# A change to a kernel

A Trainium2 kernel in raw Bass. Each change is traced through the code before it is run; then its result is given, and at the end why.

## The inputs

The reference program's inputs, by name, type and shape:

~~~text
L0_attn_x: float32 [2, 1024, 256]
L0_attn_Wq: float32 [256, 2048]
L0_attn_Wk: float32 [256, 512]
L0_attn_Wv: float32 [256, 512]
L0_attn_Wo: float32 [2048, 256]
L0_attn_head_scale: float32 [1, 16, 1, 1]
L0_ffn_gamma: float32 [256]
L0_ffn_beta: float32 [256]
L0_ffn_mu: float32 [256, 16, 128]
L0_ffn_scale: float32 [1]
L0_ffn_W1: float32 [16, 256, 64]
L0_ffn_b1: float32 [16, 64]
L0_ffn_W2: float32 [16, 64, 256]
L0_ffn_b2: float32 [16, 256]
~~~

## The kernel

This version passes the check below. Parts that the changes do not touch are left out, as marked.

~~~python
from collections import Counter
from contextlib import ExitStack
import concourse.bass as bass
import numpy as np
from concourse import mybir
F32 = mybir.dt.float32
F32R = mybir.dt.float32r
BF16 = mybir.dt.bfloat16
ALU = mybir.AluOpType
ACT = mybir.ActivationFunctionType
AX_X = mybir.AxisListType.X
P = 128
BANK = 512
LN_EPS = 1e-5
L2_EPS = 1e-12
HIDDEN = -(2.0 ** 120)
PARTS = ((0, 0), (0, 1), (1, 0))
def plan_attention(sequences, heads, groups):
    plan, deferred, later = [], [], []
    total, share = sequences * heads, heads // groups
    tiles = [(w, p) for w in range(4) for p in range(w + 1)]
    flow = [(H, w, p) for H in range(total) for w, p in tiles]
    def settle():
        plan.extend(deferred)
        deferred[:] = later
        later.clear()
    def weights(who, n):
        plan.append((f"load_q{n % 2}" if who == "q" else f"load_{who}", n))
        if who == "k":
            plan.append(("scale_k", n))
        plan.extend([("weights_hi", who, n), ("weights_lo", who, n)])
    def out_weights(H):
        plan.extend([(kind, H) for kind in ("load_o", "scale_out", "out_hi", "out_lo")])
    def rope(who, n):
        plan.append(("project", who, n))
        deferred.extend([(kind, who, n) for kind in ("take", "swap", "times_cos", "times_sin", "rope_add")])
    def split_rope(who, n):
        plan.extend([("rope_hi", who, n), ("rope_lo", who, n)])
    def top(H, i):
        plan.extend([("scores", H, i), ("max", H, i)])
        deferred.append(("exp", H, i))
    def weigh(H, w, p):
        plan.append(("weigh", H, w, p))
        if p == w:
            deferred.extend([("invert", H, w), ("mixed_hi", H, w), ("mixed_lo", H, w)])
    def output(H, w):
        plan.extend([("output", H, w), ("add_output", H, w)])
    def turn_x(b, c):
        plan.extend([("turn_x", b, c), ("xT_hi", b, c), ("xT_lo", b, c)])
# ... lines 50 to 67 left out
    for step, (H, w, p) in enumerate(flow):
        n = step % len(tiles)
        following, ahead = H + 1 < total, H + 2 < total
# ... lines 71 to 114 left out
def attention(nc, y_sb, kept_1, mu_loaded, mu_d, x_d, wq_d, wk_d, wv_d, wo_d, head_scale_d, cos_d, sin_d, ident_d, hidden_d):
    B, N, D = x_d.shape
    DH = P
    HEADS = wq_d.shape[1] // DH
    GROUPS = wk_d.shape[1] // DH
    SHARE = HEADS // GROUPS
    TILES = N // P
    KT = D // P
    SCALE = DH ** -0.5
    PAIR = 2 * P
    assert TILES == 8 and KT == 2
    plan = plan_attention(B, HEADS, GROUPS)
    kinds, at = {}, {}
    for item in plan:
        at[item] = kinds.get(item[0], 0)
        kinds[item[0]] = at[item] + 1
    def count(kind, *which):
        return at[(kind, *which)] + 1
    HELD = 3
    QUERIES = 2
    BANKS = {"turn_x": 2, "project": 2, "turn_v": 2, "output": 1}
    def banks_of(item):
        return (2 if item[2] >= 4 else 1) if item[0] == "scores" else BANKS[item[0]]
    ring_at, ring_before, held, place = {}, {}, {}, 0
    for item in plan:
# ... lines 140 to 153 left out
    with ExitStack() as ctx:
        def sb(name, shape, dt=F32):
            return ctx.enter_context(nc.sbuf_tensor(name, shape, dt))
        def psum(name, shape, dt=F32):
            return ctx.enter_context(nc.psum_tensor(name, shape, dt))
        def sem(name):
            return ctx.enter_context(nc.semaphore(name))
# ... lines 161 to 182 left out
        hidden = sb("hidden", [P, P])
        hidden_b = sb("hidden_b", [P, P], BF16)
        head_scale = sb("head_scale", [P, HEADS])
        unit = sb("unit", [P, 2])
# ... lines 187 to 192 left out
        done = {kind: sem(f"{kind}_done") for kind in kinds}
# ... lines 194 to 196 left out
        def wait_stage(engine, kind, *which):
            if (kind, *which) in at:
                engine.wait_ge(done[kind], count(kind, *which))
        def ring_cols(item, start, width):
            lo = ring_at[item] * BANK + start
            return ring[:, lo:lo + width]
        def sequence(who, n):
            return n // (HEADS if who == "q" else GROUPS)
        def columns(who, n):
            first = n % (HEADS if who == "q" else GROUPS) * DH
            return slice(first, first + DH)
        def column(one, like):
            return one.rearrange("p (a b) -> p a b", b=1).broadcast_to(list(like.shape))
        def width_of(w, p):
            return 3 * P if p == w else 4 * P
# ... lines 212 to 249 left out
        def _(pe):
            pe.wait_ge(consts_ready, 2)
            def free_ring(item):
                for kind, *which in ring_before[item]:
                    if kind == "turn_x":
                        pe.wait_ge(done["xT_lo"], count("xT_lo", *which))
                    if kind == "project":
                        pe.wait_ge(done["take"], count("take", *which))
                    if kind == "turn_v":
                        pe.wait_ge(done["v_lo"], count("v_lo", *which))
                    if kind == "scores":
                        pe.wait_ge(done["exp"], count("exp", *which))
                    if kind == "output":
                        pe.wait_ge(done["add_output"], count("add_output", *which))
            for item in plan:
# ... lines 265 to 293 left out
                if kind == "scores":
                    H, i = which
                    G = H // SHARE
# ... lines 297 to 456 left out
                        last = nc.vector.scalar_tensor_tensor(y_row, ring_cols(("output", H, w), t * D, D), inv_sum[:, H % 2, i:i + 1],
                                                              y_row, ALU.mult, ALU.add)
                    last.then_inc(done[kind], 1)
        @block.gpsimd
        def _(pool):
# ... lines 462 to 465 left out
            for kind, *which in plan:
# ... lines 467 to 506 left out
                if kind == "times_cos":
                    pool.wait_ge(done["take"], count("take", who, n))
                    pool.wait_ge(tables_loaded, 3 * 16)
                    if order >= 2:
                        pool.wait_ge(done["rope_lo"], count("rope_lo", *ropes[order - 2]))
                    nc.gpsimd.tensor_tensor(part, taken[:, :], cos_sb[:, :], ALU.mult).then_inc(done[kind], 1)
                if kind == "times_sin":
                    pool.wait_ge(done["swap"], 32 * count("swap", who, n))
                    nc.gpsimd.tensor_tensor(rotated[:, :], rotated[:, :], sin_sb[:, :], ALU.mult).then_inc(done[kind], 1)
                if kind == "rope_add":
                    pool.wait_ge(done["times_cos"], count("times_cos", who, n))
                    pool.wait_ge(done["times_sin"], count("times_sin", who, n))
                    nc.gpsimd.tensor_tensor(part, part, rotated[:, :], ALU.add).then_inc(done[kind], 1)
                if kind == "rope_lo":
                    dst = kT[:, n % 2] if who == "k" else qT[:, n % QUERIES]
                    pool.wait_ge(done["rope_hi"], count("rope_hi", who, n))
                    nc.gpsimd.tensor_tensor(dst[:, 1, :], part, dst[:, 0, :].bitcast(F32), ALU.subtract).then_inc(done[kind], 1)
def plan_experts(sequences, experts, tiles):
    plan = []
    total, pairs = sequences * experts, tiles // 2
    add = plan.append
    def moments(b, ts):
        plan.extend([("stats", b, t) for t in ts])
    def deviations(b):
        plan.extend([(kind, b) for kind in ("vary", "std_1", "inv_1", "std_2", "inv_2")])
    def rows(which, b, j):
        if which == "a":
            plan.extend([("normal", b, j), ("gamma", b, which, j), ("affine", b, which, j), ("squares", b, j)])
        elif b:
            plan.extend([("gamma", b, which, j), ("affine", b, which, j)])
    def units(b, j):
        plan.extend([("unit", b, j), ("turn_unit", b, j), ("unit_hi", b, j), ("unit_lo", b, j)])
    def lengths(b):
        plan.extend([("length", b), ("inv_length", b)])
    def split_rows(b, j):
        plan.extend([("rows_hi", b, j), ("rows_lo", b, j)])
    def logits(g):
        plan.extend([("logits", g), ("top", g), ("exp", g), ("keep", g), ("run", g)])
    def turn(g):
        for half in range(2):
            plan.extend([("turn", g, half), ("turned_hi", g, half), ("turned_lo", g, half)])
    def weigh(v, k):
        plan.extend([("shift", v, k), ("weight", v, k), ("weight_hi", v, k), ("weight_lo", v, k)])
    def output(v, k):
        plan.extend([("output", v, k), ("slot_hi", v, k), ("slot_lo", v, k)])
    def spread(v, ts):
        for t in ts:
            plan.extend([("spread", v, t), ("combine", v, t)])
            if v % 4 == 3:
                plan.extend([("finish", v // 4, t), ("stats_3", v // 4, t)])
    add(("mu_hi", 0))
    add(("mu_lo", 0))
    moments(0, range(tiles))
    for i in range(4):
        plan.extend([("mu_squares", i), ("mu_sums", i)])
    deviations(0)
    plan.extend([("mu_norms",), ("mu_inv",)])
    for j in range(pairs):
        rows("a", 0, j)
    lengths(0)
    for j in range(pairs):
        units(0, j)
    logits(0)
    for j in range(pairs):
        split_rows(0, j)
    for i in range(1, 4):
        plan.extend([("mu_hi", i), ("mu_lo", i)])
    for s in range(total + 4):
        u, j = divmod(s, 4)
        v = u - 1
        live = s < total
        if j == 3 and live:
            plan.extend([("peaks", u, 0), ("peaks", u, 1), ("peak", u, 0), ("peak", u, 1)])
            if u % 4:
                plan.extend([("fade", u), ("faded", u)])
        if s and s - 1 < total:
            plan.extend([("gather", s - 1), ("gathered", s - 1)])
        if live:
            turn(s)
        if v >= 0:
            if j == 0:
                weigh(v, 0)
            if j == 1:
                output(v, 0)
                output(v, 1)
            if j == 2:
                spread(v, (0, 1))
            if j == 3:
                spread(v, (4, 5))
        if s and s - 1 < total:
            plan.extend([("turn_gathered", s - 1), ("take", s - 1)])
        if s + 1 < total:
            logits(s + 1)
        if v >= 0:
            if j == 0:
                weigh(v, 1)
                plan.extend([("hidden", v, 0), ("hidden", v, 1), ("gelu", v, 0), ("gelu", v, 1)])
                weigh(v, 2)
                weigh(v, 3)
            if j == 1:
                output(v, 2)
                output(v, 3)
            if j == 2:
                spread(v, (2, 3))
        if j == 3 and live:
            for half in range(2):
                plan.extend([("wide", u, half), ("widened_b" if half else "widened_a", u)])
        if v >= 0 and j == 3:
            spread(v, (6, 7))
            if v % 4 == 3:
                plan.extend([("std_3", v // 4), ("normal_3", v // 4)])
        if sequences > 1:
            if s in (1, 2, 3, 4):
                moments(1, (2 * (s - 1), 2 * (s - 1) + 1))
            if s == 5:
                deviations(1)
            if s in (6, 7, 8, 9):
                rows("a", 1, s - 6)
            if s == 10:
                lengths(1)
            if s == 13:
                rows("b", 1, 0)
                rows("b", 1, 1)
            if s == 14:
                for k in range(pairs):
                    units(1, k)
                    if k + 2 < pairs:
                        rows("b", 1, k + 2)
            if s == 15:
                rows("c", 1, 0)
                rows("c", 1, 1)
            if s == 16:
                for k in range(pairs):
                    split_rows(1, k)
                    if k + 2 < pairs:
                        rows("c", 1, k + 2)
    return plan
def soft_experts(nc, y_sb, kept_1, mu_loaded, gamma_d, beta_d, mu_d, scale_d, w1_d, b1_d, w2_d, b2_d, ident_d, out_d):
    B, N, D = out_d.shape
    _, E, S = mu_d.shape
    H = w1_d.shape[2]
    TILES = N // P
    KT = D // P
    ES = E * S
    UNIT = 4
    UNITS = B * E // UNIT
    PER = E // UNIT
    WIDE = D + 2
    assert S == P and KT == 2 and E == 16 and TILES == 8
    plan = plan_experts(B, E, TILES)
    kinds, at = {}, {}
    for item in plan:
        at[item] = kinds.get(item[0], 0)
        kinds[item[0]] = at[item] + 1
    def count(kind, *which):
        return at[(kind, *which)] + 1
    SMALL = ("gather", "turn_gathered", "hidden", "output")
    TURNED = ("turn", "turn_unit", "peaks", "wide")
    small_fills = [item for item in plan if item[0] in SMALL]
    small_at = {item: n for n, item in enumerate(small_fills)}
# ... lines 667 to 670 left out
    with ExitStack() as ctx:
        def sb(name, shape, dt=F32):
            return ctx.enter_context(nc.sbuf_tensor(f"ffn_{name}", shape, dt))
        def psum(name, shape, dt=F32):
            return ctx.enter_context(nc.psum_tensor(f"ffn_{name}", shape, dt))
        def sem(name):
            return ctx.enter_context(nc.semaphore(f"ffn_{name}"))
        mu = sb("mu", [P, 2, KT, ES], F32R)
        rowsT = sb("rowsT", [P, 2, KT, N], F32R)
        rows = sb("rows", [P, 2, TILES, D], F32R)
# ... lines 681 to 683 left out
        slots = sb("slots", [P, 2, UNIT, WIDE], F32R)
        dispatch = sb("dispatch", [P, 2, TILES, S], F32R)
        exps = sb("exps", [P, N])
        scaled = sb("scaled", [P, 2, D])
        gathered = sb("gathered", [P, KT, UNIT, S])
        hidden = sb("hidden_h", [P, UNIT, S])
        w1_sb = sb("w1_sb", [P, KT, UNIT, H])
        w2_sb = sb("w2_sb", [P, UNIT, D])
        run = sb("run", [P, N])
# ... lines 693 to 695 left out
        b1_sb = sb("b1_sb", [H, E])
        gamma = sb("gamma", [P, D])
# ... lines 698 to 705 left out
        inv_1 = sb("inv_1", [P, B, TILES])
        inv_2 = sb("inv_2", [P, B, TILES])
# ... lines 708 to 712 left out
        total = sb("total", [P, 2])
        inv_total = sb("inv_total", [P, 2])
        peak = sb("peak", [P, 2, TILES])
        fade = sb("fade", [P, 2, TILES])
# ... lines 717 to 719 left out
        small = psum("small", [P, 2, BANK])
        spread_ps = psum("spread", [P, 2, BANK])
        done = {kind: sem(f"{kind}_done") for kind in kinds}
# ... lines 723 to 726 left out
        squares = mixed[:, :, :].rearrange("p t d -> p (t d)")
        first_rows = kept_0[:, 2:4, :].rearrange("p k (t d) -> p (k t) d", d=D)
        first_units = kept_0[:, 0:2, :].rearrange("p k (t d) -> p (k t) d", d=D)
        def chunk(i):
            return slice(i * BANK, (i + 1) * BANK)
        def square_chunk(i):
            return squares[:, i % 2 * N:(i % 2 + 1) * N].rearrange("p (c n) -> p c n", c=KT)
        def y_row(b, t, n=1):
            return y_sb[:, b * TILES + t:b * TILES + t + n, :]
        def flat(tile):
            return tile.rearrange("p t d -> p (t d)")
        def rows_at(b, which, j):
            if b == 0:
                return first_rows[:, 2 * j:2 * j + 2, :]
            return later[:, later_at["gamma", b, which, j] % 2]
        def units_at(b, j):
            return first_units[:, 2 * j:2 * j + 2, :] if b == 0 else rows_at(b, "b", j)
        def small_at_item(item):
            return small[:, small_at[item] % 2, 0:D]
        def turned_at_item(item):
            return turned[:, turned_at[item] % 2, :]
        block = ctx.enter_context(nc.Block())
        @block.sync
        def _(sp):
            sp.dma_start(ident[:, :], ident_d).then_inc(consts_loaded, 16)
            sp.dma_start(gamma[:, :], gamma_d.rearrange("(a d) -> a d", a=1).broadcast_to([P, D])).then_inc(consts_loaded, 16)
            sp.dma_start(beta[:, :], beta_d.rearrange("(a d) -> a d", a=1).broadcast_to([P, D])).then_inc(consts_loaded, 16)
            sp.dma_start(scale[:, :], scale_d.rearrange("(a d) -> a d", a=1).broadcast_to([P, 1])).then_inc(consts_loaded, 16)
            sp.dma_start(b1_sb[:, :], b1_d.rearrange("e h -> h e"), allow_slow_non_contiguous=True).then_inc(consts_loaded, 16)
            def load_weights(v):
                e = v % PER * UNIT
                if v:
                    sp.wait_ge(done["hidden"], count("hidden", v - 1, 1))
                for c in range(KT):
                    sp.dma_start(w1_sb[:, c], w1_d[e:e + UNIT, c * P:(c + 1) * P, :].rearrange("e p h -> p e h")).then_inc(w1_loaded, 16)
                if v:
                    sp.wait_ge(done["output"], count("output", v - 1, UNIT - 1))
                sp.dma_start(w2_sb[0:H], w2_d[e:e + UNIT].rearrange("e h d -> h e d")).then_inc(w2_loaded, 16)
                sp.dma_start(w2_sb[H:H + 1], b2_d[e:e + UNIT].rearrange("(a e) d -> a e d", a=1)).then_inc(w2_loaded, 16)
            load_weights(0)
            for v in range(1, UNITS):
                load_weights(v)
                if v % PER == 2 and v > PER:
                    sp.wait_ge(done["normal_3"], v // PER)
                    sp.dma_start(out_d[v // PER - 1].rearrange("(t p) d -> p t d", p=P),
                                 y_sb[:, (v // PER - 1) * TILES:v // PER * TILES, :]).then_inc(stored, 16)
            sp.wait_ge(done["normal_3"], B)
            sp.dma_start(out_d[B - 1].rearrange("(t p) d -> p t d", p=P), y_sb[:, (B - 1) * TILES:B * TILES, :]).then_inc(stored, 16)
            sp.wait_ge(stored, 16 * B)
        @block.tensor
        def _(pe):
# ... lines 778 to 780 left out
            def free_small(item):
                n = small_at[item]
                if n >= 2:
                    kind, *which = small_fills[n - 2]
                    if kind == "gather":
                        pe.wait_ge(done["gathered"], count("gathered", *which))
                    if kind == "turn_gathered":
                        pe.wait_ge(done["take"], count("take", *which))
                    if kind == "hidden":
                        pe.wait_ge(done["gelu"], count("gelu", *which))
                    if kind == "output":
                        pe.wait_ge(done["slot_lo"], count("slot_lo", *which))
                else:
                    pe.wait_ge(done["mu_norms"], 1)
# ... lines 795 to 808 left out
            for item in plan:
# ... lines 810 to 843 left out
                if kind == "turn":
                    g, half = which
                    pe.wait_ge(done["exp"], g + 1)
                    free_turned(item)
                    for t in range(4):
# ... lines 849 to 851 left out
                if kind == "gather":
                    (g,) = which
                    pe.wait_ge(done["turned_lo"], count("turned_lo", g, 1))
                    if g % E == 0:
                        pe.wait_ge(done["rows_lo"], count("rows_lo", g // E, TILES // 2 - 1))
                    free_small(item)
                    for t in range(TILES):
                        for n, (a, m) in enumerate(PARTS):
                            last = nc.tensor.matmul(small_at_item(item), dispatch[:, a, t, :], rows[:, m, t, :],
                                                    start=t == 0 and n == 0, stop=t == TILES - 1 and n == 2)
                    last.then_inc(done[kind], 1)
                if kind == "turn_gathered":
                    (g,) = which
                    pe.wait_ge(done["gathered"], g + 1)
                    free_small(item)
                    for c in range(KT):
# ... lines 868 to 870 left out
                if kind == "hidden":
                    v, pair = which
                    pe.wait_ge(done["take"], count("take", v * UNIT + 2 * pair + 1))
                    pe.wait_ge(w1_loaded, (v + 1) * KT * 16)
                    free_small(item)
                    for k in range(2):
                        for c in range(KT):
                            last = nc.tensor.matmul(small_at_item(item)[0:H, k * S:(k + 1) * S], w1_sb[:, c, 2 * pair + k, :],
                                                    gathered[:, c, 2 * pair + k, :], start=c == 0, stop=c == KT - 1)
                    last.then_inc(done[kind], 1)
                if kind == "output":
                    v, k = which
                    pe.wait_ge(done["gelu"], count("gelu", v, k // 2))
                    pe.wait_ge(w2_loaded, (v + 1) * 32)
                    free_small(item)
                    nc.tensor.matmul(small_at_item(item), hidden[0:H + 1, k, :], w2_sb[0:H + 1, k, :], start=True, stop=True
                                     ).then_inc(done[kind], 1)
                if kind == "peaks":
                    v, half = which
                    pe.wait_ge(done["run"], (v + 1) * UNIT)
                    free_turned(item)
                    for t in range(4):
# ... lines 893 to 895 left out
                if kind == "wide":
                    v, half = which
                    pe.wait_ge(done["peak"], count("peak", v, half))
                    free_turned(item)
                    for t in range(4):
# ... lines 901 to 903 left out
                if kind == "spread":
                    v, t = which
                    if t == 0:
                        pe.wait_ge(done["weight_lo"], count("weight_lo", v, UNIT - 1))
                        pe.wait_ge(done["slot_lo"], count("slot_lo", v, UNIT - 1))
                        pe.wait_ge(slot_ones_ready, 2)
                    if count(kind, *which) > 2:
                        pe.wait_ge(done["combine"], count(kind, *which) - 2)
                    for k in range(UNIT):
                        for n, (a, m) in enumerate(PARTS):
# ... lines 914 to 917 left out
        def _(act):
            act.wait_ge(mu_loaded, 16)
            for item in plan:
# ... lines 921 to 990 left out
                if kind == "turned_hi":
                    g, half = which
                    act.wait_ge(done["turn"], count("turn", g, half))
                    if g:
                        act.wait_ge(done["gather"], g)
                    nc.scalar.activation(flat(dispatch[:, 0, 4 * half:4 * half + 4, :]), turned_at_item(("turn", g, half)), ACT.Copy
                                         ).then_inc(done[kind], 1)
                if kind == "take":
                    (g,) = which
                    v, k = divmod(g, UNIT)
                    act.wait_ge(done["turn_gathered"], g + 1)
                    if v:
                        act.wait_ge(done["hidden"], count("hidden", v - 1, k // 2))
                    nc.scalar.activation(gathered[:, :, k, :], small_at_item(("turn_gathered", g)).rearrange("p (c n) -> p c n", c=KT),
                                         ACT.Copy).then_inc(done[kind], 1)
                if kind == "gelu":
                    v, pair = which
                    act.wait_ge(done["hidden"], count("hidden", v, pair))
                    if v:
                        act.wait_ge(done["output"], count("output", v - 1, 2 * pair + 1))
                    for k in range(2):
                        e = v % PER * UNIT + 2 * pair + k
                        last = nc.scalar.activation(hidden[0:H, 2 * pair + k, :],
                                                    small_at_item(("hidden", v, pair))[0:H, k * S:(k + 1) * S], ACT.Gelu,
                                                    bias=b1_sb[:, e:e + 1])
                    last.then_inc(done[kind], 1)
                if kind == "slot_hi":
                    v, k = which
                    act.wait_ge(done["output"], count("output", v, k))
                    if v:
                        act.wait_ge(done["spread"], count("spread", v - 1, TILES - 1))
                    nc.scalar.activation(slots[:, 0, k, 0:D], small_at_item(("output", v, k)), ACT.Copy).then_inc(done[kind], 1)
                if kind == "faded":
                    (v,) = which
                    act.wait_ge(done["fade"], count("fade", v))
                    nc.scalar.activation(fade[:, v % 2, :], fade[:, v % 2, :], ACT.Exp).then_inc(done[kind], 1)
                if kind == "widened_a":
                    (v,) = which
                    act.wait_ge(done["wide"], count("wide", v, 0))
                    if v:
                        act.wait_ge(done["shift"], v * UNIT)
                    nc.scalar.activation(peak_wide[:, 0:BANK], turned_at_item(("wide", v, 0)), ACT.Copy).then_inc(done[kind], 1)
                if kind == "weight":
                    v, k = which
                    act.wait_ge(done["shift"], count("shift", v, k))
                    nc.scalar.activation(kept[v % 2][:, k, :], kept[v % 2][:, k, :], ACT.Exp).then_inc(done[kind], 1)
                if kind == "weight_hi":
# ... lines 1038 to 1043 left out
        def _(dve):
            steps = [0]
            def step(instruction):
                instruction.then_inc(dve_step, 1)
                steps[0] += 1
            def settle():
                dve.wait_ge(dve_step, steps[0])
# ... lines 1051 to 1054 left out
            def moments(source, b, t):
                step(nc.vector.bn_stats(bn[:, t % 2, :], source))
                settle()
                step(nc.vector.bn_aggr(mean_var[:, b, t, :], bn[:, t % 2, :]))
            def variances(b):
                return mean_var[:, b, :, 1:2].rearrange("p t a -> p (t a)")
            for item in plan:
# ... lines 1062 to 1125 left out
                    nc.vector.tensor_tensor(rowsT[:, 1, :, cols], turned_at_item(("turn_unit", b, j)).rearrange("p (c n) -> p c n", c=KT),
                                            rowsT[:, 0, :, cols].bitcast(F32), ALU.subtract).then_inc(done[kind], 1)
# ... lines 1128 to 1138 left out
                if kind == "run":
# ... lines 1140 to 1146 left out
                    else:
                        dve.wait_ge(done["run"], g)
                        nc.vector.tensor_tensor(run[:, :], run[:, :], one, ALU.max).then_inc(done[kind], 1)
                if kind == "turned_lo":
                    g, half = which
                    dve.wait_ge(done["turned_hi"], count("turned_hi", g, half))
                    nc.vector.tensor_tensor(flat(dispatch[:, 1, 4 * half:4 * half + 4, :]), turned_at_item(("turn", g, half)),
                                            flat(dispatch[:, 0, 4 * half:4 * half + 4, :]).bitcast(F32), ALU.subtract).then_inc(done[kind], 1)
                if kind == "gathered":
                    (g,) = which
                    dve.wait_ge(done["exp"], g + 1)
                    step(nc.vector.reciprocal(inv_total[:, g % 2:g % 2 + 1], total[:, g % 2:g % 2 + 1]))
                    settle()
                    dve.wait_ge(done["gather"], g + 1)
                    if g >= 2:
                        dve.wait_ge(done["turn_gathered"], g - 1)
                    nc.vector.tensor_scalar(scaled[:, g % 2, :], small_at_item(("gather", g)), inv_total[:, g % 2:g % 2 + 1], None, ALU.mult
                                            ).then_inc(done[kind], 1)
                if kind == "slot_lo":
                    v, k = which
                    dve.wait_ge(done["slot_hi"], count("slot_hi", v, k))
                    nc.vector.tensor_tensor(slots[:, 1, k, 0:D], small_at_item(("output", v, k)), slots[:, 0, k, 0:D].bitcast(F32),
                                            ALU.subtract).then_inc(done[kind], 1)
                if kind == "peak":
                    v, half = which
                    dve.wait_ge(done["peaks"], count("peaks", v, half))
                    if v >= 2:
                        dve.wait_ge(done["wide"], count("wide", v - 2, 1))
                    nc.vector.tensor_reduce(peak[:, v % 2, 4 * half:4 * half + 4],
                                            turned_at_item(("peaks", v, half)).rearrange("p (t s) -> p t s", s=P), AX_X, ALU.max
                                            ).then_inc(done[kind], 1)
                if kind == "fade":
                    (v,) = which
                    dve.wait_ge(done["peak"], 2 * v + 2)
                    if v >= 2:
                        dve.wait_ge(done["combine"], count("combine", v - 2, TILES - 1))
                    nc.vector.tensor_tensor(fade[:, v % 2, :], peak[:, 1 - v % 2, :], peak[:, v % 2, :], ALU.subtract).then_inc(done[kind], 1)
                if kind == "widened_b":
                    (v,) = which
# ... lines 1186 to 1188 left out
                    nc.vector.tensor_copy(peak_wide[:, BANK:N], turned_at_item(("wide", v, 1))).then_inc(done[kind], 1)
# ... lines 1190 to 1262 left out
_INS = ["L0_attn_x", "L0_attn_Wq", "L0_attn_Wk", "L0_attn_Wv", "L0_attn_Wo", "L0_attn_head_scale", "L0_ffn_gamma",
        "L0_ffn_beta", "L0_ffn_mu", "L0_ffn_scale", "L0_ffn_W1", "L0_ffn_b1", "L0_ffn_W2", "L0_ffn_b2"]
_OUTS = [((2, 1024, 256), "float32")]
def constants(positions, head, base=10000.0):
    powers = (np.arange(0, head, 2, dtype=np.float32) / np.float32(head)).astype(np.float64)
    inv_freq = (1.0 / np.power(base, powers)).astype(np.float32)
    angles = (inv_freq[:, None] * np.arange(positions, dtype=np.float32)[None, :]).astype(np.float64)
    cos, sin = np.cos(angles).astype(np.float32), np.sin(angles).astype(np.float32)
    later = np.arange(P)[None, :] > np.arange(P)[:, None]
    return {"const_cos": np.concatenate([cos, cos]), "const_sin": np.concatenate([-sin, sin]),
            "const_ident": np.eye(P, dtype=np.float32),
            "const_hidden": np.where(later, np.float32(HIDDEN), np.float32(0.0))}
def program(nc, x, wq, wk, wv, wo, head_scale, gamma, beta, mu, scale, w1, b1, w2, b2, cos, sin, ident, hidden, out):
    B, N, D = x.shape
    with (nc.sbuf_tensor("y_sb", [P, B * N // P, D], F32) as y_sb,
          nc.sbuf_tensor("kept_1", [P, 4, N], F32) as kept_1, nc.semaphore("mu_loaded") as mu_loaded):
        attention(nc, y_sb, kept_1, mu_loaded, mu, x, wq, wk, wv, wo, head_scale, cos, sin, ident, hidden)
        soft_experts(nc, y_sb, kept_1, mu_loaded, gamma, beta, mu, scale, w1, b1, w2, b2, ident, out)
def kernel(**inputs):
# ... lines 1282 to 1287 left out
    for name in _INS:
        a = _np.ascontiguousarray(inputs[name])
        arrays[f"in_{name}_dram"] = a
        args.append(nc.dram_tensor(f"in_{name}_dram", a.shape, _mybir.dt.from_np(a.dtype), kind="ExternalInput").ap())
    for name, a in constants(1024, 128).items():
        arrays[f"{name}_dram"] = a
        args.append(nc.dram_tensor(f"{name}_dram", a.shape, _mybir.dt.from_np(a.dtype), kind="ExternalInput").ap())
    for i, (shape, dtype) in enumerate(_OUTS):
        dt = _mybir.dt.from_np(_np.dtype(dtype))
        args.append(nc.dram_tensor(f"out_{i}_dram", shape, dt, kind="ExternalOutput").ap())
# ... lines 1298 to 1302 left out
~~~

## The check

Each version is built for the chip and then run in the instruction-level simulator with its race detector on. The run must end, and the outputs must be finite and agree with the reference within bounds. A version can fail by a data race, a semaphore race, a deadlock, NaN or inf, wrong values, a read of memory that it has not written, or a refusal by the build. The simulator fills memory that was never written with NaN and refuses most reads of bytes that still belong to an earlier tile. The race detector takes semaphore waits and drains, with what follows from them, as order. Queue order serves between TensorE's matmuls and transposes, except in the row-tile case below; on another engine it does not order a compute instruction's write after an earlier compute instruction's read, whatever the distance. It also counts as data races, when nothing orders them, two engines on one PSUM bank and 32-partition quadrant, reads included; two matmuls from different row tiles of one tiling mode into one bank and quadrant; and two Pool instructions in which different Q7 cores both read or both write the same 16 partitions, the cores being counted from each operand's start partition. A wait on an engine's compute instruction covers its earlier compute instructions. Most reads of SBUF or PSUM bytes last written under another tensor's name are refused, padding included.

## Change 1, to the kernel above

~~~diff
--- before.py
+++ after.py
@@ -524,122 +524,121 @@
 def plan_experts(sequences, experts, tiles):
     plan = []
     total, pairs = sequences * experts, tiles // 2
-    add = plan.append
+    units = total // 4
+    def put(*items):
+        plan.extend(items)
     def moments(b, ts):
-        plan.extend([("stats", b, t) for t in ts])
+        put(*[("stats", b, t) for t in ts])
     def deviations(b):
-        plan.extend([(kind, b) for kind in ("vary", "std_1", "inv_1", "std_2", "inv_2")])
-    def rows(which, b, j):
-        if which == "a":
-            plan.extend([("normal", b, j), ("gamma", b, which, j), ("affine", b, which, j), ("squares", b, j)])
-        elif b:
-            plan.extend([("gamma", b, which, j), ("affine", b, which, j)])
-    def units(b, j):
-        plan.extend([("unit", b, j), ("turn_unit", b, j), ("unit_hi", b, j), ("unit_lo", b, j)])
-    def lengths(b):
-        plan.extend([("length", b), ("inv_length", b)])
-    def split_rows(b, j):
-        plan.extend([("rows_hi", b, j), ("rows_lo", b, j)])
-    def logits(g):
-        plan.extend([("logits", g), ("top", g), ("exp", g), ("keep", g), ("run", g)])
-    def turn(g):
-        for half in range(2):
-            plan.extend([("turn", g, half), ("turned_hi", g, half), ("turned_lo", g, half)])
-    def weigh(v, k):
-        plan.extend([("shift", v, k), ("weight", v, k), ("weight_hi", v, k), ("weight_lo", v, k)])
-    def output(v, k):
-        plan.extend([("output", v, k), ("slot_hi", v, k), ("slot_lo", v, k)])
+        put(*[(kind, b) for kind in ("vary", "std_1", "inv_1", "std_2", "inv_2")])
+    def turn_unit(b, j):
+        put(("unit", b, j), ("turn_unit", b, j), ("unit_hi", b, j), ("unit_lo", b, j))
+    def output(v, pair):
+        put(("output", v, pair), ("slot_hi", v, pair), ("slot_lo", v, pair))
     def spread(v, ts):
-        for t in ts:
-            plan.extend([("spread", v, t), ("combine", v, t)])
-            if v % 4 == 3:
-                plan.extend([("finish", v // 4, t), ("stats_3", v // 4, t)])
-    add(("mu_hi", 0))
-    add(("mu_lo", 0))
+        if 0 <= v < units:
+            for t in ts:
+                put(("spread", v, t), ("combine", v, t))
+                if v % 4 == 3:
+                    put(("finish", v // 4, t), ("stats_3", v // 4, t))
+    def last_norm(b):
+        put(("std_3", b), ("normal_3", b))
+    def early(s):
+        if sequences == 1:
+            return
+        if s in (1, 2, 3, 4):
+            moments(1, (2 * s - 2, 2 * s - 1))
+        if s == 5:
+            deviations(1)
+        if s in (6, 7, 8, 9):
+            put(("normal", 1, s - 6), ("gamma", 1, "a", s - 6))
+        if s in (7, 8, 9, 10):
+            put(("affine", 1, "a", s - 7), ("squares", 1, s - 7))
+        if s == 11:
+            put(("length", 1), ("inv_length", 1), ("gamma", 1, "b", 0), ("gamma", 1, "b", 1))
+        if s == 13:
+            put(("affine", 1, "b", 0), ("affine", 1, "b", 1))
+        if s == 14:
+            turn_unit(1, 0)
+            put(("gamma", 1, "b", 2))
+            turn_unit(1, 1)
+            put(("gamma", 1, "b", 3), ("affine", 1, "b", 2))
+            turn_unit(1, 2)
+            put(("gamma", 1, "c", 0), ("affine", 1, "b", 3))
+            turn_unit(1, 3)
+            put(("gamma", 1, "c", 1))
+        if s == 15:
+            put(("affine", 1, "c", 0), ("affine", 1, "c", 1))
+        if s == 16:
+            for k in range(pairs):
+                put(("rows_hi", 1, k), ("rows_lo", 1, k))
+                if k + 2 < pairs:
+                    put(("gamma", 1, "c", k + 2), ("affine", 1, "c", k + 2))
+    put(("mu_hi", 0), ("mu_lo", 0))
     moments(0, range(tiles))
     for i in range(4):
-        plan.extend([("mu_squares", i), ("mu_sums", i)])
+        put(("mu_squares", i), ("mu_sums", i))
     deviations(0)
-    plan.extend([("mu_norms",), ("mu_inv",)])
+    put(("mu_norms",), ("mu_inv",))
     for j in range(pairs):
-        rows("a", 0, j)
-    lengths(0)
+        put(("normal", 0, j), ("gamma", 0, "a", j))
     for j in range(pairs):
-        units(0, j)
-    logits(0)
+        put(("affine", 0, "a", j), ("squares", 0, j))
+    put(("length", 0), ("inv_length", 0))
     for j in range(pairs):
-        split_rows(0, j)
+        turn_unit(0, j)
+    put(("logits", 0), ("top", 0), ("exp", 0), ("keep", 0), ("run", 0))
+    for j in range(pairs):
+        put(("rows_hi", 0, j), ("rows_lo", 0, j))
     for i in range(1, 4):
-        plan.extend([("mu_hi", i), ("mu_lo", i)])
-    for s in range(total + 4):
+        put(("mu_hi", i), ("mu_lo", i))
+    for s in range(total + 9):
         u, j = divmod(s, 4)
         v = u - 1
-        live = s < total
+        live, ahead, behind = s < total, s + 1 < total, 0 < s <= total
+        ripe = 0 <= v < units
         if j == 3 and live:
-            plan.extend([("peaks", u, 0), ("peaks", u, 1), ("peak", u, 0), ("peak", u, 1)])
+            put(("peaks", u, 0), ("peaks", u, 1), ("peak", u, 0), ("peak", u, 1))
             if u % 4:
-                plan.extend([("fade", u), ("faded", u)])
-        if s and s - 1 < total:
-            plan.extend([("gather", s - 1), ("gathered", s - 1)])
+                put(("fade", u), ("faded", u))
+        if behind:
+            put(("gather", s - 1), ("gathered", s - 1))
         if live:
-            turn(s)
-        if v >= 0:
+            for half in range(2):
+                put(("turn", s, half), ("turned_hi", s, half), ("turned_lo", s, half))
+        if j == 0:
+            spread(v - 1, (6, 7))
+            if v - 1 >= 0 and (v - 1) % 4 == 3 and v - 1 < units:
+                last_norm((v - 1) // 4)
+        if ripe and j == 1:
+            output(v, 0)
+        if ripe and j in (1, 2):
+            put(("weight", v, 2 * j - 1), ("weight_hi", v, 2 * j - 1))
+        if j == 3:
+            spread(v, (2, 3))
+        if behind:
+            put(("turn_gathered", s - 1), ("take", s - 1))
+        if ripe and j == 0:
+            put(("hidden", v))
+        if ahead:
+            put(("logits", s + 1), ("top", s + 1), ("exp", s + 1), ("keep", s + 1), ("run", s + 1))
+        if ripe:
             if j == 0:
-                weigh(v, 0)
+                put(("gelu", v), ("weight", v, 0), ("weight_hi", v, 0), ("weight_lo", v, 0))
             if j == 1:
-                output(v, 0)
+                put(("weight_lo", v, 1))
                 output(v, 1)
+                put(("weight", v, 2), ("weight_hi", v, 2), ("weight_lo", v, 2))
             if j == 2:
-                spread(v, (0, 1))
-            if j == 3:
-                spread(v, (4, 5))
-        if s and s - 1 < total:
-            plan.extend([("turn_gathered", s - 1), ("take", s - 1)])
-        if s + 1 < total:
-            logits(s + 1)
-        if v >= 0:
-            if j == 0:
-                weigh(v, 1)
-                plan.extend([("hidden", v, 0), ("hidden", v, 1), ("gelu", v, 0), ("gelu", v, 1)])
-                weigh(v, 2)
-                weigh(v, 3)
-            if j == 1:
-                output(v, 2)
-                output(v, 3)
-            if j == 2:
-                spread(v, (2, 3))
+                put(("weight_lo", v, 3))
+        if j == 2:
+            spread(v, (0, 1))
         if j == 3 and live:
-            for half in range(2):
-                plan.extend([("wide", u, half), ("widened_b" if half else "widened_a", u)])
-        if v >= 0 and j == 3:
-            spread(v, (6, 7))
-            if v % 4 == 3:
-                plan.extend([("std_3", v // 4), ("normal_3", v // 4)])
-        if sequences > 1:
-            if s in (1, 2, 3, 4):
-                moments(1, (2 * (s - 1), 2 * (s - 1) + 1))
-            if s == 5:
-                deviations(1)
-            if s in (6, 7, 8, 9):
-                rows("a", 1, s - 6)
-            if s == 10:
-                lengths(1)
-            if s == 13:
-                rows("b", 1, 0)
-                rows("b", 1, 1)
-            if s == 14:
-                for k in range(pairs):
-                    units(1, k)
-                    if k + 2 < pairs:
-                        rows("b", 1, k + 2)
-            if s == 15:
-                rows("c", 1, 0)
-                rows("c", 1, 1)
-            if s == 16:
-                for k in range(pairs):
-                    split_rows(1, k)
-                    if k + 2 < pairs:
-                        rows("c", 1, k + 2)
+            put(("wide", u, 0), ("widened_a", u), ("wide", u, 1), ("widened_b", u))
+            put(*[("shift", u, k) for k in range(4)])
+        if j == 3:
+            spread(v, (4, 5))
+        early(s)
     return plan
 def soft_experts(nc, y_sb, kept_1, mu_loaded, gamma_d, beta_d, mu_d, scale_d, w1_d, b1_d, w2_d, b2_d, ident_d, out_d):
     B, N, D = out_d.shape
@@ -742,7 +741,7 @@
         def units_at(b, j):
             return first_units[:, 2 * j:2 * j + 2, :] if b == 0 else rows_at(b, "b", j)
         def small_at_item(item):
-            return small[:, small_at[item] % 2, 0:D]
+            return small[:, small_at[item] % 2, :]
         def turned_at_item(item):
             return turned[:, turned_at[item] % 2, :]
         block = ctx.enter_context(nc.Block())
@@ -756,11 +755,11 @@
             def load_weights(v):
                 e = v % PER * UNIT
                 if v:
-                    sp.wait_ge(done["hidden"], count("hidden", v - 1, 1))
+                    sp.wait_ge(done["hidden"], v)
                 for c in range(KT):
                     sp.dma_start(w1_sb[:, c], w1_d[e:e + UNIT, c * P:(c + 1) * P, :].rearrange("e p h -> p e h")).then_inc(w1_loaded, 16)
                 if v:
-                    sp.wait_ge(done["output"], count("output", v - 1, UNIT - 1))
+                    sp.wait_ge(done["output"], count("output", v - 1, 1))
                 sp.dma_start(w2_sb[0:H], w2_d[e:e + UNIT].rearrange("e h d -> h e d")).then_inc(w2_loaded, 16)
                 sp.dma_start(w2_sb[H:H + 1], b2_d[e:e + UNIT].rearrange("(a e) d -> a e d", a=1)).then_inc(w2_loaded, 16)
             load_weights(0)
@@ -857,7 +856,7 @@
                     free_small(item)
                     for t in range(TILES):
                         for n, (a, m) in enumerate(PARTS):
-                            last = nc.tensor.matmul(small_at_item(item), dispatch[:, a, t, :], rows[:, m, t, :],
+                            last = nc.tensor.matmul(small_at_item(item)[:, 0:D], dispatch[:, a, t, :], rows[:, m, t, :],
                                                     start=t == 0 and n == 0, stop=t == TILES - 1 and n == 2)
                     last.then_inc(done[kind], 1)
                 if kind == "turn_gathered":
@@ -869,22 +868,24 @@
                                                    ident[:, :])
                     last.then_inc(done[kind], 1)
                 if kind == "hidden":
-                    v, pair = which
-                    pe.wait_ge(done["take"], count("take", v * UNIT + 2 * pair + 1))
+                    (v,) = which
+                    pe.wait_ge(done["take"], (v + 1) * UNIT)
                     pe.wait_ge(w1_loaded, (v + 1) * KT * 16)
                     free_small(item)
-                    for k in range(2):
+                    for k in range(UNIT):
                         for c in range(KT):
-                            last = nc.tensor.matmul(small_at_item(item)[0:H, k * S:(k + 1) * S], w1_sb[:, c, 2 * pair + k, :],
-                                                    gathered[:, c, 2 * pair + k, :], start=c == 0, stop=c == KT - 1)
+                            last = nc.tensor.matmul(small_at_item(item)[0:H, k * S:(k + 1) * S], w1_sb[:, c, k, :],
+                                                    gathered[:, c, k, :], start=c == 0, stop=c == KT - 1)
                     last.then_inc(done[kind], 1)
                 if kind == "output":
-                    v, k = which
-                    pe.wait_ge(done["gelu"], count("gelu", v, k // 2))
+                    v, pair = which
+                    pe.wait_ge(done["gelu"], v + 1)
                     pe.wait_ge(w2_loaded, (v + 1) * 32)
                     free_small(item)
-                    nc.tensor.matmul(small_at_item(item), hidden[0:H + 1, k, :], w2_sb[0:H + 1, k, :], start=True, stop=True
-                                     ).then_inc(done[kind], 1)
+                    for k in range(2):
+                        last = nc.tensor.matmul(small_at_item(item)[:, k * D:(k + 1) * D], hidden[0:H + 1, 2 * pair + k, :],
+                                                w2_sb[0:H + 1, 2 * pair + k, :], start=True, stop=True)
+                    last.then_inc(done[kind], 1)
                 if kind == "peaks":
                     v, half = which
                     pe.wait_ge(done["run"], (v + 1) * UNIT)
@@ -905,7 +906,7 @@
                     v, t = which
                     if t == 0:
                         pe.wait_ge(done["weight_lo"], count("weight_lo", v, UNIT - 1))
-                        pe.wait_ge(done["slot_lo"], count("slot_lo", v, UNIT - 1))
+                        pe.wait_ge(done["slot_lo"], count("slot_lo", v, 1))
                         pe.wait_ge(slot_ones_ready, 2)
                     if count(kind, *which) > 2:
                         pe.wait_ge(done["combine"], count(kind, *which) - 2)
@@ -1000,26 +1001,26 @@
                     v, k = divmod(g, UNIT)
                     act.wait_ge(done["turn_gathered"], g + 1)
                     if v:
-                        act.wait_ge(done["hidden"], count("hidden", v - 1, k // 2))
-                    nc.scalar.activation(gathered[:, :, k, :], small_at_item(("turn_gathered", g)).rearrange("p (c n) -> p c n", c=KT),
+                        act.wait_ge(done["hidden"], v)
+                    nc.scalar.activation(gathered[:, :, k, :], small_at_item(("turn_gathered", g))[:, 0:D].rearrange("p (c n) -> p c n", c=KT),
                                          ACT.Copy).then_inc(done[kind], 1)
                 if kind == "gelu":
+                    (v,) = which
+                    act.wait_ge(done["hidden"], v + 1)
+                    if v:
+                        act.wait_ge(done["output"], count("output", v - 1, 1))
+                    for k in range(UNIT):
+                        e = v % PER * UNIT + k
+                        last = nc.scalar.activation(hidden[0:H, k, :], small_at_item(("hidden", v))[0:H, k * S:(k + 1) * S], ACT.Gelu,
+                                                    bias=b1_sb[:, e:e + 1])
+                    last.then_inc(done[kind], 1)
+                if kind == "slot_hi":
                     v, pair = which
-                    act.wait_ge(done["hidden"], count("hidden", v, pair))
-                    if v:
-                        act.wait_ge(done["output"], count("output", v - 1, 2 * pair + 1))
-                    for k in range(2):
-                        e = v % PER * UNIT + 2 * pair + k
-                        last = nc.scalar.activation(hidden[0:H, 2 * pair + k, :],
-                                                    small_at_item(("hidden", v, pair))[0:H, k * S:(k + 1) * S], ACT.Gelu,
-                                                    bias=b1_sb[:, e:e + 1])
-                    last.then_inc(done[kind], 1)
-                if kind == "slot_hi":
-                    v, k = which
-                    act.wait_ge(done["output"], count("output", v, k))
+                    act.wait_ge(done["output"], count("output", v, pair))
                     if v:
                         act.wait_ge(done["spread"], count("spread", v - 1, TILES - 1))
-                    nc.scalar.activation(slots[:, 0, k, 0:D], small_at_item(("output", v, k)), ACT.Copy).then_inc(done[kind], 1)
+                    nc.scalar.activation(slots[:, 0, 2 * pair:2 * pair + 2, 0:D],
+                                         small_at_item(("output", v, pair)).rearrange("p (k d) -> p k d", k=2), ACT.Copy).then_inc(done[kind], 1)
                 if kind == "faded":
                     (v,) = which
                     act.wait_ge(done["fade"], count("fade", v))
@@ -1160,13 +1161,14 @@
                     dve.wait_ge(done["gather"], g + 1)
                     if g >= 2:
                         dve.wait_ge(done["turn_gathered"], g - 1)
-                    nc.vector.tensor_scalar(scaled[:, g % 2, :], small_at_item(("gather", g)), inv_total[:, g % 2:g % 2 + 1], None, ALU.mult
+                    nc.vector.tensor_scalar(scaled[:, g % 2, :], small_at_item(("gather", g))[:, 0:D], inv_total[:, g % 2:g % 2 + 1], None, ALU.mult
                                             ).then_inc(done[kind], 1)
                 if kind == "slot_lo":
-                    v, k = which
-                    dve.wait_ge(done["slot_hi"], count("slot_hi", v, k))
-                    nc.vector.tensor_tensor(slots[:, 1, k, 0:D], small_at_item(("output", v, k)), slots[:, 0, k, 0:D].bitcast(F32),
-                                            ALU.subtract).then_inc(done[kind], 1)
+                    v, pair = which
+                    dve.wait_ge(done["slot_hi"], count("slot_hi", v, pair))
+                    ks = slice(2 * pair, 2 * pair + 2)
+                    nc.vector.tensor_tensor(slots[:, 1, ks, 0:D], small_at_item(("output", v, pair)).rearrange("p (k d) -> p k d", k=2),
+                                            slots[:, 0, ks, 0:D].bitcast(F32), ALU.subtract).then_inc(done[kind], 1)
                 if kind == "peak":
                     v, half = which
                     dve.wait_ge(done["peaks"], count("peaks", v, half))
~~~

### Trace

1. Hunks in order.
- `plan_experts`: rewritten with `put`. `shift` moves to the end of step 4u+3, and weights are spread over j = 0, 1, 2. `hidden` and `gelu` become one item per unit and `output` one per pair. Spreads move later. For sequence 1, `gamma` and `affine` are separated, except for c2 and c3. The loop runs to `total + 9`.
- `small_at_item`: returns the whole 512-column bank instead of `0:D`.
- `load_weights`: waits become `done["hidden"] >= v` and `count("output", v - 1, 1)`.
- `gather`: sliced to `0:D`. `hidden`: four experts in one bank. `output`: two matmuls at columns 0 and 256.
- `spread`: `slot_lo` count with index 1.
- ACT `take`, `gelu`, `slot_hi`, and DVE `gathered`, `slot_lo`: re-indexed and widened.

2. Python forms. `put(("hidden", v))` passes one tuple, so `(v,) = which` works. The old helper `units` is now the integer `total // 4`. With `sequences` 2 and `experts` 16, total is 32 and units is 8. No later line calls the old helpers.

3. Does the loop end cover everything? `s` runs 0 to 40. For v = 7 spreads come at s = 34 (tiles 0, 1) and s = 35 (2, 3 then 4, 5). At s = 36, u is 9 and v is 8, so `spread(v - 1, (6, 7))` gives tiles 6 and 7 and `last_norm(1)` follows. At s = 40, v - 1 is 8 and `0 <= v < units` stops the spread. The first sequence's `last_norm(0)` comes at s = 20. Each tile is planned once, in order 0 to 7.

4. Deadlock method: every engine walks the same list, so a wait on an item earlier in the list cannot close a cycle. The changed positions need that test.
- `hidden(v)` at s = 4v+4 waits for `(v + 1) * UNIT` takes. Take 4v+3 is emitted just before it in that step.
- `take` for v waits `done["hidden"] >= v`. Its first item is at s = 4v+1, after `hidden(v-1)` at 4v.
- `gelu(v)` waits `count("output", v - 1, 1)`, at s = 4v+1.
- `output(v, 0)` at 4v+5 follows `gelu(v)` at 4v+4.
- `slot_hi(v, 0)` waits for spread (v-1, 7), at s = 4v+4, one step earlier.

5. Ring `small`. For a middle unit the fills run: j = 0: gather, turn_gathered, hidden. j = 1: gather, output 0, turn_gathered, output 1. j = 2 and j = 3: gather, turn_gathered.
- `hidden` replaces that step's gather, freed by `gathered`, planned earlier.
- j = 1 gather replaces turn_gathered, freed by `take`.
- output 0 replaces hidden: `count("gelu", *which)` with `which` = (v,) exists.
- turn_gathered replaces gather. output 1 replaces output 0: `count("slot_lo", v, 0)`, planned right after output 0.
- j = 2 gather replaces turn_gathered, and turn_gathered replaces output 1, freed by `slot_lo(v, 1)`.
All freeing items precede. `slot_lo` waits for `slot_hi`, so its completion covers both readers of the bank.

6. PSUM shapes. `hidden` writes four 128-column groups, 512 fp32, exactly one 2 KiB bank. Does `start=c == 0` of expert k+1 spoil expert k? The Trainium skill's PSUM page says that `first_mm` clears bits over the bank but leaves data. Expert k has finished both c before k+1 begins, so no partial sum is open. The two output matmuls are single ones and close the same way. `gelu` reads `k * S:(k + 1) * S` on rows `0:H`, what was written.

7. Do any reads reach unwritten columns of the widened bank? `take` and `gathered` now cut `[:, 0:D]`. `slot_hi` and `slot_lo` read all 512, both halves written by `output`. The `turn_gathered` destination is partly left out, so its column slice cannot be quoted.

8. Operand legality. `slots[:, 0, 2 * pair:2 * pair + 2, 0:D]` is [128, 2, 256] with row step WIDE, and the source `"p (k d) -> p k d"` has the same shape. ACT and DVE may read PSUM, and `slot_lo` has one PSUM and one SBUF input. The partition comes from dim 0 alone.

9. Weights order. Per unit: `weight` 0 at j = 0; 1 and 2 at j = 1; 3 at j = 2. `weight_hi` and `weight_lo` keep the order 0, 1, 2, 3, so `count("weight_lo", v, UNIT - 1)` still covers four. `weight_lo(v, 3)` is put before `spread(v, (0, 1))`. The waits inside `weight_hi` are left out; spread (v-1, 7), its natural release, is planned earlier in step 4v+4.

10. `shift` early. It follows `widened_b(u)`, whose chain runs back through `wide`, `peak` and `peaks` to `done["run"] >= (v + 1) * UNIT`. So `run`'s reads of that unit's `kept` are finished. `widened_a` waits `done["shift"] >= v * UNIT`: the previous unit's four, planned four steps before. The next `keep` for the same half is item 4u+8 at s = 4u+7, after `weight_lo(u, 3)` at 4u+6. The wait in `keep` is left out.

11. `fade`. `fade(u)` at s = 4u+3 waits combine (u-2, 7), now at s = 4u. For u = 2: 11 against 8. No cycle, and the slot is not overwritten early. `peak(v)` waits `wide(v - 2, 1)` and is unmoved.

12. Sequence 1 rows, a two-slot ring through `later_at`. Fills stay a0 to a3, b0 to b3, c0 to c3. a2 at s = 8 follows `squares` 0 at s = 7; a3 at 9 follows squares 1 at 8. b0 and b1 at 11 follow squares 2 (s = 9) and 3 (s = 10). In s = 14, b2 follows turn_unit 0, b3 turn_unit 1, c0 turn_unit 2, c1 turn_unit 3. Each affine precedes its unit. In s = 16, c2 and c3 follow rows_lo 0 and 1. Releases precede throughout.

13. Data of sequence 1. `logits(15)` is put in s = 14 before `early(14)` rewrites `rowsT`, and `logits(16)` in s = 15 follows all the units. `gather(15)` in s = 16 precedes `rows_hi(1, 0)`, and `gather(16)` in s = 17 follows `rows_lo(1, 3)`.

14. DMA queue. `load_weights(v)` refills `w1_sb` after the one increment of `hidden(v-1)`, which sits on its last matmul, and `w2_sb` after both outputs. At v = 6, `done["normal_3"] >= 1` is met by s = 20, needing only `hidden(4)`-era items. No cycle.

15. DVE write after read: `reciprocal` for g rewrites `inv_total[:, g % 2]`, last read by `gathered(g-2)`. It waits `done["exp"] >= g + 1`. `top(g)` still sits in step g-1, after `gathered(g-2)`; the body joining `top` to `exp` is left out, and the relative order is as before.

16. Weighing. No printed line gives a failure. The riskiest new access is the `output` pair in one bank, reused by `turn_gathered`. It is closed by `pe.wait_ge(done["slot_lo"], count("slot_lo", *which))`. What remains is the left-out waits around `kept`, the weights and the `later` ring. The forecast is a pass.

Verdict before the run: it passes the check (chance of passing: 82 in 100).

### Result

The version passed the check.

## Why change 1 passed

A near version deadlocked:

~~~text
DeadlockException: Deadlock detected!
simulate(): machine quiescent with 7 timeline(s) still parked — deadlock:
  Core 0: PE waits for DVE, DVE waits for PE.
  Core 0: PE is stuck at I-15240 (EventSemaphore, just before kernel.py:912): ffn_weight_lo_done (Sem190) is 3 and must be >= 4. DVE I-19041 (TensorTensor, kernel.py:1192) would add 1, but comes 23 instructions after I-19001, where DVE is stuck; 28 more instructions would add to it.
[cut]
~~~

From that version to this one:

~~~diff
--- before.py
+++ after.py
@@ -613,6 +613,6 @@
         if ripe and j == 1:
             output(v, 0)
-        if ripe and j:
-            put(("weight", v, j), ("weight_hi", v, j))
+        if ripe and j in (1, 2):
+            put(("weight", v, 2 * j - 1), ("weight_hi", v, 2 * j - 1))
         if j == 3:
             spread(v, (2, 3))
@@ -625,8 +625,11 @@
         if ripe:
             if j == 0:
-                put(("gelu", v), ("weight", v, 0), ("weight_hi", v, 0))
+                put(("gelu", v), ("weight", v, 0), ("weight_hi", v, 0), ("weight_lo", v, 0))
             if j == 1:
+                put(("weight_lo", v, 1))
                 output(v, 1)
-            put(("weight_lo", v, j))
+                put(("weight", v, 2), ("weight_hi", v, 2), ("weight_lo", v, 2))
+            if j == 2:
+                put(("weight_lo", v, 3))
         if j == 2:
             spread(v, (0, 1))
~~~

The place where the new schedule could most easily have broken is the order of `weight_lo` and `spread` in `plan_experts`. The tile-0 `spread` holds PE at `pe.wait_ge(done["weight_lo"], count("weight_lo", v, UNIT - 1))`, so all four splits of the unit must come earlier in the list than `spread(v, (0, 1))`. At j = 2 the change puts `("weight", v, 3)` and `("weight_hi", v, 3)`, then `put(("weight_lo", v, 3))`, and only after that the spread.

The near version put `("weight_lo", v, j)` in each step j, so the fourth came at j = 3, one step after the spread that needs it. Its message shows this for unit 0: `ffn_weight_lo_done` is 3 and must be >= 4. PE waits there. DVE, which would add the fourth increment with I-19041, is stuck 23 instructions earlier at I-19001, likely the wait of `combine` for that same `spread`. The 28 further increments are units 1 to 7, four each.

The rule comes from the code and the message: each of these two engines issues its instructions in list order, so a wait on an item that the other engine reaches only past its own wait on this one is never met. The other moved waits point backwards in the list, and `free_small` finds each freed item planned earlier.

The trace in hindsight. The forecast was right. Step 9 decided it, with "`weight_lo(v, 3)` is put before `spread(v, (0, 1))`"; that is exactly the pair which the near version reversed.

Step 4 is false in "every engine walks the same list": the sync engine runs its own loop, `for v in range(1, UNITS)`, and does not walk `plan`. Step 14 examined that queue separately, so the outcome does not change.

Steps 7, 9, 10 and 15 left open the `turn_gathered` columns, the waits in `weight_hi` and `keep`, and the body between `top` and `exp`. Steps 10 and 12 also rest on unprinted bodies. The pass settles these doubts for the simulator's check; a run on a chip is not run.

To carry over. When a shared plan is reordered so that one item waits for a count of four, check that the fourth producer stands before that item in the list, not merely in the same unit.
